# A change to a kernel

A Trainium2 kernel in raw Bass. Each change is traced through the code before it is run; then its result is given, and at the end why.

## The inputs

From the reference program:

~~~python
kernel_name = 'mk_seq_preln_d1_jaxref_r8_4bca52'
_drawn_inputs = setup_inputs
def setup_inputs(seed: int=0):
    np.random.seed(seed)
    _w = jnp.asarray
    def _L0_attn_setup():
        import jax, jax.numpy as jnp
        import numpy as np
        ROPE_BASE = 10000.0
        def _rope_tables(T, head_dim, dtype):
            inv_freq = 1.0 / ROPE_BASE ** (jnp.arange(0, head_dim, 2, dtype=jnp.float32) / head_dim)
            freqs = jnp.arange(T, dtype=jnp.float32)[:, None] * inv_freq[None, :]
            freqs = jnp.repeat(freqs, 2, axis=-1)
            return (jnp.cos(freqs).astype(dtype), jnp.sin(freqs).astype(dtype))
        def _rotate_half(x):
            x = x.reshape(x.shape[:-1] + (-1, 2))
            x1, x2 = (x[..., 0], x[..., 1])
            return jnp.stack((-x2, x1), axis=-1).reshape(x.shape[:-2] + (-1,))
        def _apply_rope(x, cos, sin):
            return x * cos[None, None] + _rotate_half(x) * sin[None, None]
        key = jax.random.key(seed)
        k1, k2, k3 = jax.random.split(key, 3)
        B, T, C = (4, 256, 128)
        x = jax.random.normal(k1, (B, T, C), dtype=jnp.float32)
        W_attn = jax.random.normal(k2, (C, 3 * C), dtype=jnp.float32) * 0.02
        W_proj = jax.random.normal(k3, (C, C), dtype=jnp.float32) * 0.02
        return {'x': x, 'W_attn': W_attn, 'W_proj': W_proj}
    _L0_attn_in = _L0_attn_setup()
    def _L0_ffn_setup():
        import jax, jax.numpy as jnp
        import numpy as np
        from jax.scipy.special import logsumexp
        EPS = 1e-06
        SINKHORN_ITERS = 8
        TEMPERATURE = 1.0
        def sinkhorn(logits):
            t = jnp.log(jnp.clip(logits, EPS)) / TEMPERATURE
            for _ in range(SINKHORN_ITERS):
                t = t - logsumexp(t, axis=-2, keepdims=True)
                t = t - logsumexp(t, axis=-1, keepdims=True)
            return jnp.exp(t)
        key = jax.random.key(seed)
        k1, k2, k3 = jax.random.split(key, 3)
        b, n, d, e, h = (4, 512, 128, 8, 1)
        x = jax.random.normal(k1, (b, n, d), dtype=jnp.float32)
        gate_w = jax.random.normal(k2, (h, d, e), dtype=jnp.float32)
        experts = jax.random.normal(k3, (e, d, d), dtype=jnp.float32) * 0.02
        return {'x': x, 'gate_w': gate_w, 'experts': experts}
    _L0_ffn_in = _L0_ffn_setup()
    _d = {'L0_attn_x': _L0_attn_in['x'], 'L0_attn_W_attn': _L0_attn_in['W_attn'], 'L0_attn_W_proj': _L0_attn_in['W_proj'], 'L0_ffn_gate_w': _L0_ffn_in['gate_w'], 'L0_ffn_experts': _L0_ffn_in['experts']}
    _x0 = _d['L0_attn_x']
    _d['L0_attn_x'] = jax.random.normal(jax.random.fold_in(jax.random.key(seed), 1), (8, 512, 128), dtype=_x0.dtype)
    del _x0
    return _d
def setup_inputs(seed=0):
    import zlib
    import numpy as np
    out = dict(_drawn_inputs(seed))
    spreads = {}
    factors = {'L0_attn_W_attn': 5.65, 'L0_attn_W_proj': 3.685}
    for name, (base, spread) in spreads.items():
        noise = np.random.default_rng([zlib.crc32(name.encode()), seed]).standard_normal(out[name].shape)
        drawn = base * np.exp(spread * noise) if base else spread * noise
        out[name] = jnp.asarray(drawn.astype(out[name].dtype))
    for name, factor in factors.items():
        out[name] = (out[name] * factor).astype(out[name].dtype)
    return out
~~~

## The kernel

This version passes the check below. Parts that the changes do not touch are left out, as marked.

~~~python
import numpy as np
import concourse.bass as bass
from concourse import mybir
from contextlib import ExitStack
F32 = mybir.dt.float32
F16 = mybir.dt.float16
BF16 = mybir.dt.bfloat16
U32 = mybir.dt.uint32
ACT = mybir.ActivationFunctionType
ALU = mybir.AluOpType
AX = mybir.AxisListType
B, T, C = 8, 512, 128
H, HD = 16, 8
E = 8
P = 128
TB = T // P
PAIRS = H // 2
TOPK = T // E
SINKHORN_ITERS = 8
# ... lines 20 to 35 left out
EXTRAS = {(0, 1): "xnT n", (0, 2): "q n", (0, 3): "qs n", (0, 4): "k n", (1, 0): "ks n",
# ... lines 37 to 52 left out
AT = {(i, kb): (c, col) for c, parts in enumerate(CHUNKS) for i, kb, col in parts}
BANK = [0, 1, 2, 0, 1, 2, 0, 1, 2, 1]
BACK = [4, 2, 4, 3, 3, 3, 3, 3, 3, 2]
NZ = 8
ZEROED = {0: 2, 1: 6, 3: 6, 2: 8}
def _shared_bank_order():
    order = []
    for s in range(4):
        for kind, i in STEP:
            if kind == "x" and (s, i) in EXTRAS:
                order.append(EXTRAS[s, i])
            elif kind == "mx":
                order.append(f"mx{s}")
            elif kind == "ot":
                order.append(f"ot{s - 1}" if s > 0 else "ot3 p")
    return order
MISC = _shared_bank_order()
MISC_START = ["xnT n"]
# ... lines 71 to 83 stand in the diff
        self.order = [m.split()[0] for m in order
                      if (prev or not m.endswith("p")) and (nxt or not m.endswith("n"))]
        if order is MISC_START:
            self.base = 0
        elif order is MISC_END:
            self.base = b * len(MISC) + len(MISC_START) - PREV - NEXT
        elif not prev:
            self.base = len(MISC_START)
        else:
            self.base = b * len(MISC) + (len(MISC_START) - PREV)
    def extra(self, s, x):
        name, _, kind = EXTRAS.get((s, x), "").partition(" ")
        return name if (kind == "n" and self.nxt) or (kind == "p" and self.prev) else None
    def misc(self, name):
        return self.base + self.order.index(name)
def build(nc, x_in, w_qkv, w_swap, w_proj, gate_w, experts, rope, tri, ident, small, out):
    ctx = ExitStack()
    with ctx:
        def sb(name, shape, dt=F32):
            return ctx.enter_context(nc.sbuf_tensor(name, shape, dt))
        def sem(name):
            return ctx.enter_context(nc.semaphore(name))
        YS = sb("YS", [P, 22 * E * C])
        taken = [0]
        def arena(shape, dt=F32, keep=P):
            n = int(np.prod(shape[1:]))
            words = n if dt == F32 else n // 2
            v = YS[:, taken[0]:taken[0] + words]
# ... lines 112 to 119 left out
        assert STORED * E * C <= taken[0] <= 22 * E * C
        WQKV = sb("WQKV", [P, 3 * C])
        WSWAP = sb("WSWAP", [P, 2 * C])
        WPROJ = sb("WPROJ", [P, C])
        WGATE = sb("WGATE", [P, E])
        WEXP = sb("WEXP", [P, E, C])
# ... lines 126 to 134 left out
        X = sb("X", [P, B * TB, C])
        LG = sb("LG", [P, B * TB, E])
        VP = [sb(f"VP{i}", [P, TB * VKB]) for i in range(2)]
        XN = sb("XN", [P, TB, C])
# ... lines 139 to 141 left out
        RSTD = sb("RSTD", [P, B * TB])
        SHIFT = sb("SHIFT", [P, B * TB])
# ... lines 144 to 152 left out
        Y = sb("Y", [P, TB, C])
        YT = sb("YT", [P, T])
        XN2 = sb("XN2", [P, TB, C])
# ... lines 156 to 162 left out
        GATES = sb("GATES", [P, TB, B, E])
        SCALED = sb("SCALED", [P, B, TB, E])
        RINV = sb("RINV", [P, B * TB])
        RSC = sb("RSC", [P, B * TB])
        CSUM = sb("CSUM", [P, B, E])
        CSC = sb("CSC", [P, B, E])
        GT = [sb(f"GT{i}", [B * E, T]) for i in range(2)]
        TOPV = [sb(f"TOPV{i}", [B * E, 8]) for i in range(2)]
        TOPI = sb("TOPI", [B * E, TOPK], U32)
        TOPF = sb("TOPF", [B * E, 2, TOPK])
        IT = sb("IT", [P, B * E // 2])
        TOKEN = sb("TOKEN", [P, T], F16)
        OH = [sb(f"OH{i}", [P, T], BF16) for i in range(4)]
        RT = sb("RT", [B * E, T])
        KEY = sb("KEY", [P, TB * B, E])
        KMAX = sb("KMAX", [P, B * TB])
# ... lines 179 to 190 stand in the diff
        ROWP = [ROWB[:, T * i:T * i + T] for i in range(3)]
        PVB = ctx.enter_context(nc.psum_tensor("PVB", [P, T], F32))
        MB = ctx.enter_context(nc.psum_tensor("MB", [P, T], F32))
        MBH = MB[:, :].bitcast(BF16)
        MB4 = MB[:, :].rearrange("p (a c) -> p a c", a=TB)
# ... lines 196 to 202 stand in the diff
        x_first = sem("x_first_loaded")
        x_rest = sem("x_rest_loaded")
        weights = sem("weights_loaded")
        tables = sem("tables_loaded")
        later_weights = sem("later_weights_loaded")
        first_full = sem("first_projections")
        built = sem("constants_built")
        first_turned = sem("first_turned")
        one_rows = sem("one_rows_loaded")
        rows_ready = sem("score_rows_ready")
        row_max = sem("row_max_done")
        nmax_high = sem("minus_max_high")
        nmax_ready = sem("minus_max_ready")
        chunk_ready = sem("score_chunk_ready")
        exp_done = sem("exp_done")
# ... lines 218 to 233 left out
        sink_prod = [sem(f"sinkhorn_product_{h}") for h in range(2)]
        sink_sum = [sem(f"sinkhorn_sum_{h}") for h in range(2)]
        sink_step = [sem(f"sinkhorn_step_{h}") for h in range(2)]
        gt_ready = sem("gates_transposed")
        top_found = sem("top_eight_found")
        top_placed = sem("top_eight_placed")
        top_removed = sem("top_eight_removed")
        topi_ready = sem("top_indices")
        it_ready = sem("indices_transposed")
        onehot = sem("onehot_ready")
        onehot_used = sem("onehot_used")
        w_ready = sem("weights_of_experts")
        xs_ready = [sem("xn2_even_loaded"), sem("xn2_odd_loaded")]
        y_full = sem("expert_outputs")
        y_copied = sem("expert_outputs_copied")
# ... lines 249 to 254 stand in the diff
        block = ctx.enter_context(nc.Block())
# ... lines 256 to 261 stand in the diff
            one(Batch(0, 0, prev=False))
            with eng.Fori(1, B - 2, 2) as i:
                one(Batch(i, 1))
                one(Batch(i + 1, 0))
            one(Batch(B - 1, 1, nxt=False))
        def trip(queue, b, par, w, used):
            queue.wait_ge(part[w], 3 * b + 3)
            if used:
                queue.wait_ge(chunk_ready, 4 * NC * b - 4 * NC)
            sc = scratch[w, par]
            for h in range(2):
                queue.dma_start(sc[h].rearrange("n d a t -> (d a) n t"),
                             PARTS[w][64 * h:64 * h + 64, :, :]).then_inc(stored[w], 16)
            queue.wait_ge(stored[w], 32 * b + 32)
            for h in range(2):
                rows = (QP[par] if w == 0 else KZ[par][h])[:, :, :].rearrange("p a t -> p (a t)")
                for i, n in ((0, 3), (1, 2), (2, 1)):
                    slot = Q_PART.index(i)
                    r = HEAD_ROWS * h + HD * slot
                    if w == 0:
                        src = sc[h, i].rearrange("d a t -> d (a t)")
                        src = bass.AP(tensor=src.tensor, offset=src.offset,
                                      ap=[[0, n]] + [list(x) for x in src.ap])
# ... lines 285 to 288 left out
        def _(sp):
            xv = x_in.rearrange("b (t p) c -> b p t c", p=P)
            Xv = [X[:, TB * b:TB * b + TB, :] for b in range(B)]
            sp.dma_start(Xv[0], xv[0]).then_inc(x_first, 16)
            sp.dma_start(IDF[:, :], ident).then_inc(ident_loaded, 16)
            sp.dma_start(WQKV[:, :], w_qkv).then_inc(weights, 16)
            sp.dma_start(WSWAP[:, :], w_swap).then_inc(weights, 16)
            sp.dma_start(ROPE[:, :, :], rope).then_inc(weights, 16)
            sp.dma_start(TRI[:, :], tri).then_inc(tables, 16)
            sp.dma_start(SMALL[:, :], small).then_inc(tables, 16)
            sp.dma_start(WPROJ[:, :], w_proj).then_inc(later_weights, 16)
            sp.dma_start(WGATE[:, :], gate_w).then_inc(later_weights, 16)
            for b in range(1, B):
                sp.dma_start(Xv[b], xv[b]).then_inc(x_rest, 16)
            sp.dma_start(WEXP[:, :, :], experts.rearrange("e d o -> d e o")).then_inc(later_weights, 16)
            sp.wait_ge(built, 8)
            for i in range(2):
                for h in range(2):
                    r = MAX_ROW + 2 * h
                    sp.dma_start(KZ[i][h][r:r + 2, :, :].rearrange("p a t -> p (a t)"),
                                 ONER[:, :]).then_inc(one_rows, 16)
            trip(sp, 0, 0, 0, False)
            def one(bt):
                if bt.nxt:
                    trip(sp, bt.b + 1, 1 - bt.par, 0, bt.prev)
                    trip(sp, bt.b + 1, 1 - bt.par, 1, bt.prev)
                if bt.prev:
                    save_xn2(bt)
            def save_xn2(bt):
                sp.wait_ge(misc_free, bt.misc("xn2T") + 1)
                sp.dma_start(xn2_dram[bass.ds(bt.b - 1, 1), :, :].rearrange("a p t -> p (a t)"),
                             XN2S[:, :]).then_inc(xn2_saved, 16)
            batches(sp, one)
            def load_xn2(b):
                sp.dma_start(XS[b % 2][:, :], xn2_dram[b]).then_inc(xs_ready[b % 2], 16)
            sp.wait_ge(xn2_saved, 16 * (B - 1))
            load_xn2(0)
            load_xn2(1)
            save_xn2(Batch(B, 0, order=MISC_END))
            for b in range(2, B):
                sp.wait_ge(y_full, TB * (b - 1))
# ... lines 330 to 343 stand in the diff
        def _(pe):
            def misc(bt, name):
                n = bt.misc(name)
                if not isinstance(n, int) or n > 0:
                    pe.wait_ge(misc_free, n)
            def score_rows(b, par, s, u):
                n = 4 * NU * b + NU * s + u
                if s == 0 and u == 0:
                    pe.wait_ge(loaded[0], 96 * b + 96)
                    pe.wait_ge(loaded[1], 96 * b + 96)
                if not isinstance(b, int) or n >= BACK[u]:
                    pe.wait_ge(row_max, n + 1 - BACK[u])
                for qb, i, col in UNITS[u]:
                    pair, keys = 2 * s + i // 2, P * (qb + 1)
                    last = pe.matmul(ROWP[BANK[u]][:, col:col + keys], QP[par][0:ROWS_K, pair, P * qb:keys],
                                     KZ[par][i % 2][0:ROWS_K, pair, 0:keys], start=True, stop=True)
                last.then_inc(rows_ready, 1)
            def chunk(b, par, s, c, bt):
# ... lines 362 to 366 left out
                for i, kb, col in CHUNKS[c]:
                    pair, n = 2 * s + i // 2, T - P * kb
                    last = pe.matmul(CH[BANK[c]][:, col:col + n], KZ[par][i % 2][0:ALL_K, pair, P * kb:P * kb + P],
                                     QP[par][0:ALL_K, pair, P * kb:T], start=True, stop=True)
                last.then_inc(chunk_ready, 1)
            def values(b, par, s, kb):
# ... lines 373 to 375 left out
                for i in range(4):
                    c, col = AT[i, kb]
                    v = VKB * kb + VS * (4 * s + i)
                    last = pe.matmul(PVB[32 * i:32 * i + 32, P * kb:T], VP[par][:, v:v + 32],
# ... lines 380 to 383 left out
            def transposes(src):
                for t in range(TB):
                    last = pe.transpose(MB[:, P * t:P * t + P], src(t), IDF[:, :])
# ... lines 387 to 404 left out
            def project(bt, name, weight):
                misc(bt, name)
                pe.matmul(MB[:, :], weight, XNT[:, :], start=True, stop=True).then_inc(misc_full, 1)
            def q(bt): project(bt, "q", WQKV[:, 0:C])
            def qs(bt): project(bt, "qs", WSWAP[:, 0:C])
            def k(bt): project(bt, "k", WQKV[:, C:2 * C])
            def ks(bt): project(bt, "ks", WSWAP[:, C:2 * C])
            def by_tiles(bt, name, src, weight, n):
                misc(bt, name)
                for t in range(TB):
                    last = pe.matmul(MB[:, n * t:n * t + n], src[:, P * t:P * t + P], weight,
                                     start=True, stop=True)
                last.then_inc(misc_full, 1)
            def v(bt): by_tiles(bt, "v", XNT, WQKV[:, 2 * C:3 * C], C)
# ... lines 419 to 421 left out
            def proj(bt): by_tiles(bt, "proj", YT, WPROJ[:, :], C)
# ... lines 423 to 430 left out
            start = Batch(-1, 1, order=MISC_START)
# ... lines 432 to 434 left out
            for w, bank in zip((WQKV[:, 0:C], WSWAP[:, 0:C], WQKV[:, C:2 * C], WSWAP[:, C:2 * C]), FIRSTB):
                pe.matmul(bank, w, XNT[:, :], start=True, stop=True).then_inc(first_full, 1)
            for t in range(TB):
                last = pe.matmul(FIRSTB[4][:, C * t:C * t + C], XNT[:, P * t:P * t + P], WQKV[:, 2 * C:3 * C],
# ... lines 439 to 445 left out
            def one(bt):
                b, par = bt.b, bt.par
                for s in range(4):
# ... lines 449 to 451 left out
                    for kind, i in STEP:
                        if kind == "u" and has_next:
                            score_rows(nb, npar, ns, i)
                        elif kind == "mx":
                            max_rows(bt, b, s)
                        elif kind == "c":
                            chunk(b, par, s, i, bt)
                        elif kind == "w" and has_values:
                            chunk(vb, vpar, vs, i, bt)
                        elif kind == "v" and has_values:
                            values(vb, vpar, vs, i)
                        elif kind == "ot" and has_values:
                            out_transposed(bt, vb, vs, f"ot{vs}")
                        elif kind == "x" and bt.extra(s, i):
                            extras[bt.extra(s, i)](bt)
# ... lines 467 to 485 stand in the diff
                if half == 1:
                    last.then_inc(y_full, 1)
            step = [0]
            def experts_next(halves):
                for _ in range(halves):
                    experts_of(step[0] // 2, step[0] % 2)
                    step[0] += 1
            for kind, i in STEP:
                if kind == "w":
                    chunk(B - 1, 1, 3, i, end)
                elif kind == "v":
                    values(B - 1, 1, 3, i)
            experts_next(1)
            out_transposed(end, B - 1, 3, "ot3")
            y_transposed(end)
            experts_next(1)
            proj(end)
            experts_next(2 * DENSE_END - 2)
            xn2_transposed(end)
            logits(end)
            for i in range(SINKHORN_ITERS):
                for h in range(2):
                    pe.wait_ge(sink_prod[h], i + 1)
                    pe.matmul(SUMS[h][:, 0:TB * B * E // 2], ONES[:, :], PROD[:, h, :, :].rearrange("p t c -> p (t c)"),
                              start=True, stop=True).then_inc(sink_sum[h], 1)
                    experts_next(1)
            for h in range(2):
                pe.wait_ge(sink_prod[h], SINKHORN_ITERS + 1)
            for t in range(TB):
# ... lines 515 to 521 stand in the diff
            pe.sem_inc(onehot_used, 4)
            for j in range(B * E // 2):
# ... lines 524 to 534 stand in the diff
                act.wait_ge(misc_full, bt.misc(name) + 1)
                act.activation(dst, src, ACT.Copy).then_inc(misc_free, 1)
            def xn_taken(bt): take(bt, "xnT", XNT[:, :], MB[:, :])
            def v_taken(bt):
                dst = VP[1 - bt.par][:, :].rearrange("p (t v) -> p t v", t=TB)[:, :, 0:H * VS]
                act.wait_ge(misc_full, bt.misc("v") + 1)
                spread_v(dst, MB4).then_inc(misc_free, 1)
            def spread_v(dst, src):
                for t in range(TB):
                    last = act.activation(dst[:, t].rearrange("p (h d) -> p h d", d=VS)[:, :, 0:HD],
                                          src[:, t].rearrange("p (h d) -> p h d", d=HD), ACT.Copy)
                return last
            def normalize_x(b):
                for t in range(TB):
                    tile = bass.ds(TB * b + t, 1)
                    last = act.activation(XN[:, t, :], X[:, tile, :].rearrange("p a c -> p (a c)"), ACT.Identity,
                                          scale=RSTD[:, tile], bias=SHIFT[:, tile])
                last.then_inc(xn_ready, 1)
            def normalize_x2(b):
                act.wait_ge(ln2_rstd, b + 1)
                for t in range(TB):
                    last = act.activation(XN2[:, t, :], X[:, bass.ds(TB * b + t, 1), :].rearrange("p a c -> p (a c)"),
                                          ACT.Identity, scale=RSTD2[:, t:t + 1], bias=SHIFT2[:, t:t + 1])
                last.then_inc(xn2_ready, 1)
            def y_taken(bt): take(bt, "yT", YT[:, :], MB[:, :])
            def xn2_taken(bt):
                if not isinstance(bt.b, int) or bt.b > 1:
                    act.wait_ge(xn2_saved, 16 * bt.b - 16)
                take(bt, "xn2T", XN2S[:, :], MB[:, :])
            def cut(b, w, i):
# ... lines 565 to 567 left out
                act.activation(PARTS[w][:, i, :], RES[w][:, :], ACT.Copy).then_inc(part[w], 1)
            def exps(b, s, c):
# ... lines 570 to 572 left out
                act.activation(PT[s % 2][:, c, :], CH[BANK[c]], ACT.Exp).then_inc(exp_done, 1)
# ... lines 574 to 576 left out
            def values_taken(b, s):
                act.wait_ge(pv_done, 4 * b + s + 1)
                act.activation(OT[:, :], PVB[:, :], ACT.Copy).then_inc(pv_copied, 1)
            extras = {"xnT": xn_taken, "v": v_taken, "yT": y_taken, "xn2T": xn2_taken}
            start = Batch(-1, 1, order=MISC_START)
# ... lines 582 to 587 left out
            def one(bt):
                for s in range(4):
                    vb, vs = (bt.b, s - 1) if s > 0 else (bt.b - 1, 3)
                    for kind, i in STEP:
                        if kind == "c":
                            exps(bt.b, s, i)
                        elif kind == "w" and (s > 0 or bt.prev):
                            exps(vb, vs, i)
                        elif kind == "mx":
                            max_rows_taken(bt, bt.par, s)
                        elif (kind, i) == ("v", LAST_V) and (s > 0 or bt.prev):
                            values_taken(vb, vs)
                        elif kind == "x" and bt.extra(s, i) in extras:
# ... lines 601 to 604 left out
                            normalize_x(bt.b + 1)
                        if bt.prev and (s, kind, i) == NORMALIZE2:
                            normalize_x2(bt.b - 1)
            act.wait_ge(ln_rstd, 2)
            batches(act, one)
            end = Batch(B, 0, order=MISC_END)
            def copy_outputs(n):
                act.wait_ge(y_full, n + 1)
                act.activation(YS[:, E * C * n:E * C * n + E * C], EXPB[n % 2], ACT.Copy).then_inc(y_copied, 1)
            exps(B - 1, 3, 8)
            exps(B - 1, 3, 9)
            values_taken(B - 1, 3)
            y_taken(end)
            copy_outputs(0)
            normalize_x2(B - 1)
            copy_outputs(1)
# ... lines 621 to 634 stand in the diff
            pool.memset(ONES[:, :], 1.0).then_inc(built, 1)
            def rstd(n, stats, mv, dst, shift, done):
                pool.wait_ge(stats, n)
                pool.nop(nofuse=True)
                pool.tensor_scalar(dst, mv[:, :, 1], LN_EPS, None, ALU.add)
                pool.tensor_scalar(shift, mv[:, :, 0], -1.0, None, ALU.mult)
                pool.drain()
                pool.tensor_tensor(dst, dst, NHALF[:, 0:dst.shape[1]], ALU.pow)
                pool.drain()
                pool.tensor_tensor(shift, shift, dst, ALU.mult).then_inc(done, 1)
            def rotate(bt, w):
                b = bt.b + 1
                pool.wait_ge(misc_free, bt.misc(("qs", "ks")[w]) + 1)
                if not (isinstance(b, int) and b == 0):
                    pool.wait_ge(part[w], 3 * b)
                pool.tensor_tensor(RES[w][:, :], TC[:, :], TS[:, :], ALU.add).then_inc(resid[w], 1)
# ... lines 651 to 653 left out
            def causal(b, s, z):
# ... lines 655 to 659 left out
                else:
                    cols = [col // P for _, _, col in CHUNKS[c]]
# ... lines 662 to 668 left out
            rstd(2, ln_stats, MV[:, TB:], RSTD[:, TB:], SHIFT[:, TB:], ln_rstd)
            def one(bt):
                for s in range(4):
                    for kind, i in STEP:
                        vb, vs = (bt.b, s - 1) if s > 0 else (bt.b - 1, 3)
                        if kind == "c" and (i >= 4 or i % 2 == 1):
                            causal(bt.b, s, i - 2 if i >= 4 else i // 2)
                        if kind == "w" and (s > 0 or bt.prev):
                            causal(vb, vs, i - 2)
                        if bt.nxt and (s, kind, i) in ROTATE:
                            rotate(bt, ROTATE[s, kind, i])
                        if bt.nxt and (s, kind, i) in SUBTRACT:
                            subtract(bt.b + 1, *SUBTRACT[s, kind, i])
                        if bt.prev and (s, kind, i) == RSTD2_AT:
                            rstd(bt.b, ln2_stats, MV2, RSTD2[:, :], SHIFT2[:, :], ln2_rstd)
            batches(pool, one)
# ... lines 685 to 701 stand in the diff
            dve.memset(KZ[1][0][:, :, :].rearrange("p a t -> p (a t)").bitcast(U32), 0).then_inc(built, 1)
            def tile_of(b, t):
                return X[:, bass.ds(4 * b + t, 1), :].rearrange("p a c -> p (a c)")
            def statistics(tiles, st, mv, done):
                for t, x in enumerate(tiles):
                    dve.bn_stats(out=st[:, t, :], in_=x)
                dve.drain()
                for t in range(len(tiles)):
                    last = dve.bn_aggr(out=mv[:, t, :], in_=st[:, t, :])
                last.then_inc(done, 1)
            def cut(b, w, i):
                dve.wait_ge(resid[w], 3 * b + i + 1)
                if i == 0:
                    dve.wait_ge(stored[w], 32 * b)
                dve.tensor_copy(PARTS[w][:, i, :], RES[w][:, :]).then_inc(part[w], 1)
            def turn(bt, name, i, w, dst):
                b = bt.b + 1
                if i % 2 == 0:
                    if w == 1:
                        dve.wait_ge(resid[0], 3 * b + 1)
                    elif not (isinstance(b, int) and b == 0):
                        dve.wait_ge(resid[1], 3 * b - 2)
                dve.wait_ge(misc_full, bt.misc(name) + 1)
                dve.tensor_tensor(dst[:, :], MB[:, :], ROPE[:, i, :], ALU.mult).then_inc(misc_free, 1)
            def row_maxima(b, s, u):
                dve.wait_ge(rows_ready, 4 * NU * b + NU * s + u + 1)
                dve.nop(nofuse=True)
                for qb, i, col in UNITS[u]:
                    n = P * (qb + 1)
                    last = dve.tensor_tensor_reduce(out=JUNK[BANK[u]][:, col:col + n], in0=ROWP[BANK[u]][:, col:col + n],
                                                    in1=TRI[:, T - n:T], scale=1.0, scalar=-3e38,
                                                    op0=ALU.add, op1=ALU.max,
                                                    accum_out=MX[s % 2][:, 4 * qb + i:4 * qb + i + 1])
                last.then_inc(row_max, 1)
            def minus_max(b, s, half):
                mx = MX[s % 2][:, :].rearrange("p (a h) -> p a h", h=2)
                if half == 0:
                    dve.wait_ge(row_max, NU * (4 * b + s + 1))
                    dve.tensor_scalar(NMX[:, :, :, 0], mx, -1.0, None, ALU.mult).then_inc(nmax_high, 1)
                else:
                    dve.wait_ge(nmax_high, 4 * b + s + 1)
                    dve.scalar_tensor_tensor(out=NMX[:, :, :, 1], in0=mx, scalar=-1.0, in1=NMX[:, :, :, 0],
                                             op0=ALU.mult, op1=ALU.subtract).then_inc(nmax_ready, 1)
            def out_taken(bt, s):
                o = MB[:, :].rearrange("p (t i r) -> p t i r", t=TB, i=4)
# ... lines 747 to 749 left out
                dve.drain()
                dve.tensor_tensor(y, o[:, :, :, 0:HD], RSUM[:, :, :].unsqueeze(3).to_broadcast([P, TB, 4, HD]),
                                  ALU.mult).then_inc(misc_free, 1)
            def add_attention(bt):
                dve.wait_ge(misc_full, bt.misc("proj") + 1)
                xt = X[:, bass.ds(4 * (bt.b - 1), TB), :].rearrange("p t c -> p (t c)")
                dve.tensor_tensor(xt, MB[:, :], xt, ALU.add).then_inc(misc_free, 1)
# ... lines 757 to 761 left out
            def clip_logits(bt):
                dve.wait_ge(misc_full, bt.misc("logits") + 1)
                dve.tensor_scalar(LG[:, bass.ds(4 * (bt.b - 1), TB), :].rearrange("p t e -> p (t e)"),
                                  MB[:, 0:TB * E], CLIP_EPS, None, ALU.max).then_inc(misc_free, 1)
# ... lines 766 to 769 left out
            statistics([X[:, t, :] for t in range(TB)], ST[:, 0:TB], MV[:, 0:TB], ln_stats)
            dve.wait_ge(ln_rstd, 1)
            for t in range(TB):
                last = dve.tensor_scalar(XN[:, t, :], X[:, t, :], MV[:, t, 0:1], RSTD[:, t:t + 1], ALU.subtract, ALU.mult)
# ... lines 774 to 779 left out
            def first_turn(i):
# ... lines 781 to 783 left out
                last = dve.tensor_tensor((TC, TS)[i % 2][:, :], FIRSTB[i], ROPE[:, i, :], ALU.mult)
                if i % 2 == 1:
                    last.then_inc(first_turned, 1)
            def first_sum(w):
                dve.wait_ge(first_turned, w + 1)
                dve.tensor_tensor(RES[w][:, :], TC[:, :], TS[:, :], ALU.add).then_inc(resid[w], 1)
# ... lines 790 to 815 left out
            statistics([X[:, t, :] for t in range(TB, B * TB)], ST[:, TB:], MV[:, TB:], ln_stats)
            for u in range(NU):
                row_maxima(0, 0, u)
            def one(bt):
                b, par = bt.b, bt.par
                for s in range(4):
                    nb, npar, ns = (b, par, s + 1) if s < 3 else (b + 1, 1 - par, 0)
                    has_next, has_values = s < 3 or bt.nxt, s > 0 or bt.prev
                    for kind, i in STEP:
                        if kind == "u" and has_next:
                            row_maxima(nb, ns, i)
                        elif kind == "n":
                            minus_max(b, s, i)
                        elif kind == "ot" and has_values:
                            out_taken(bt, (s - 1) % 4)
                        elif kind == "x" and bt.extra(s, i) in extras:
# ... lines 832 to 837 left out
            end = Batch(B, 0, order=MISC_END)
# ... lines 839 to 842 left out
            dve.drain()
# ... lines 844 to 854 left out
            dve.tensor_reduce(out=RSC[:, :], in_=LG[:, :, :], axis=AX.X, op=ALU.max)
            dve.drain()
            dve.reciprocal(RINV[:, :], RSC[:, :])
            dve.drain()
            dve.tensor_tensor(KT[:, :, :, :], lg4, per_token(RINV), ALU.mult)
            dve.drain()
            for h in range(2):
                kt, _, prod, _, rsc, _ = halves(h)
                dve.tensor_tensor(prod, kt, rows(rsc), ALU.mult).then_inc(sink_prod[h], 1)
            def rescale(i, h, steps, last=False):
                kt, scaled, prod, rinv, rsc, csc = halves(h)
                csum = CSUM[:, B // 2 * h:B // 2 * h + B // 2, :]
                gates = GATES[:, :, B // 2 * h:B // 2 * h + B // 2, :].rearrange("p t b e -> p b t e")
                for step in steps:
                    if step == 0:
                        dve.wait_ge(sink_sum[h], i + 1)
                        blocks = SUMS[h][:, 0:TB * B * E // 2].rearrange("p (t b e) -> p b e t", t=TB, e=E)
                        dve.tensor_reduce(out=csum, in_=blocks, axis=AX.X, op=ALU.add).then_inc(sink_step[h], 1)
                    elif step == 1:
                        dve.wait_ge(sink_step[h], 5 * i + 1)
                        dve.reciprocal(csc, csum).then_inc(sink_step[h], 1)
                    elif step == 2:
                        dve.wait_ge(sink_step[h], 5 * i + 2)
                        dve.tensor_tensor(scaled, kt, csc.unsqueeze(2).to_broadcast([P, B // 2, TB, E]),
                                          ALU.mult).then_inc(sink_step[h], 1)
                    elif step == 3:
                        dve.wait_ge(sink_step[h], 5 * i + 3)
                        dve.tensor_reduce(out=rinv, in_=scaled.rearrange("p b t e -> p (b t) e"),
                                          axis=AX.X, op=ALU.add).then_inc(sink_step[h], 1)
                    elif step == 4:
                        dve.wait_ge(sink_step[h], 5 * i + 4)
                        dve.reciprocal(rsc, rinv).then_inc(sink_step[h], 1)
                    else:
                        dve.wait_ge(sink_step[h], 5 * i + 5)
                        dve.tensor_tensor(gates if last else prod, scaled if last else kt, rows(rsc),
                                          ALU.mult).then_inc(sink_prod[h], 1)
            def half_steps(i, last=False):
                for step in range(3):
                    rescale(i, 0, [step])
                    rescale(i - 1, 1, [step + 3])
                rescale(i, 0, [3, 4, 5], last)
                rescale(i, 1, [0, 1, 2])
            rescale(0, 0, range(6))
            rescale(0, 1, range(3))
            with dve.Fori(1, SINKHORN_ITERS - 1) as i:
# ... lines 900 to 905 stand in the diff
            ROUNDS = TOPK // 8
            for r in range(ROUNDS):
                if r > 0:
                    dve.wait_ge(top_removed, r)
                dve.max(out=TOPV[r % 2][:, :], in_=GT[r % 2][:, :]).then_inc(top_found, 1)
                dve.wait_ge(top_found, r + 1)
                if r < ROUNDS - 1:
                    if r > 0:
                        dve.wait_ge(top_placed, r)
                    dve.match_replace(out=GT[1 - r % 2][:, :], in_to_replace=TOPV[r % 2][:, :], in_values=GT[r % 2][:, :],
                                      imm_value=-1.0).then_inc(top_removed, 1)
                dve.max_index(out=TOPI[:, 8 * r:8 * r + 8], in_max=TOPV[r % 2][:, :], in_values=GT[r % 2][:, :]
                              ).then_inc(top_placed, 1)
            dve.wait_ge(top_placed, ROUNDS)
            dve.tensor_copy(TOPF[:, 0, :], TOPI[:, :])
            dve.tensor_copy(TOPF[:, 1, :], TOPI[:, :]).then_inc(topi_ready, 1)
            dve.wait_ge(it_ready, 1)
            for half in range(2):
                dve.tensor_copy(IT[64 * half:64 * half + 64, :],
                                MB[64 * half:64 * half + 64, 0:B * E].rearrange("p (c h) -> p c h", h=2)[:, :, half])
            dve.drain()
            with dve.Fori(0, B) as b:
                for e2 in range(E // 2):
                    dve.wait_ge(onehot_used, 4 * b + e2 + 1)
                    dve.tensor_scalar(OH[e2][:, :], TOKEN[:, :], IT[:, bass.ds(4 * b + e2, 1)], None,
                                      ALU.is_equal).then_inc(onehot, 1)
            dve.wait_ge(onehot_used, 4 + 4 * B)
            dve.tensor_copy(RT[:, :], ROWP[2][0:B * E, :]).then_inc(rt_ready, 1)
            dve.wait_ge(ranks_turned, 1)
# ... lines 935 to 944 stand in the diff
                              ALU.is_equal)
            dve.drain()
# ... lines 947 to 971 stand in the diff
    cols = ((2 * pair + half) * HD + d).reshape(-1)
    swap = ((2 * pair + half) * HD + (d ^ 1)).reshape(-1)
    inv = (np.float32(1.0) / np.float32(10000.0) ** (np.arange(0, HD, 2, dtype=np.float32) / np.float32(HD)))
    freqs = np.arange(T, dtype=np.float32)[:, None] * inv.astype(np.float32)[None, :]
    cos, sin = np.cos(freqs).astype(np.float32), np.sin(freqs).astype(np.float32)
    dd = d.reshape(-1)
    c = cos[:, dd // 2].T
    s = sin[:, dd // 2].T * np.where(dd % 2 == 0, -1.0, 1.0)[:, None].astype(np.float32)
    scale = np.float32(1.0) / np.sqrt(np.float32(HD))
    rope = np.stack([c * scale, s * scale, c, s], axis=1).astype(np.float32)
    tri = np.zeros((P, T), np.float32)
    q, k = np.meshgrid(np.arange(P), np.arange(P), indexing="ij")
    tri[:, T - P:] = np.where(k > q, np.float32(-3e38), np.float32(0))
    small = np.zeros((P, T + 2 * B * E - 2 + E), np.float32)
    small[:, 0:T] = np.arange(T)
# ... lines 987 to 991 left out
def kernel(L0_attn_x, L0_attn_W_attn, L0_attn_W_proj, L0_ffn_gate_w, L0_ffn_experts):
# ... lines 993 to 996 left out
    arrays = {
        "x": np.ascontiguousarray(L0_attn_x),
        "w_qkv": np.ascontiguousarray(np.concatenate([w[:, cols], w[:, C + cols], w[:, 2 * C:]], axis=1)),
        "w_swap": np.ascontiguousarray(np.concatenate([w[:, swap], w[:, C + swap]], axis=1)),
# ... lines 1001 to 1012 left out
~~~

## The check

Each version is built for the chip and then run in the instruction-level simulator with its race detector on. The run must end, and the outputs must be finite and agree with the reference within bounds. A version can fail by a data race, a semaphore race, a deadlock, NaN or inf, wrong values, a read of memory that it has not written, or a refusal by the build. The simulator fills memory that was never written with NaN and refuses most reads of bytes that still belong to an earlier tile.

## Change 1, to the kernel above

~~~diff
--- before.py
+++ after.py
@@ -71,13 +71,25 @@
 MISC_END = ["ot3 p", "yT p", "proj p", "xn2T p", "logits p"]
 PREV = sum(m.endswith("p") for m in MISC)
 NEXT = sum(m.endswith("n") for m in MISC)
-DIRECT = 5
-STORED = DIRECT * TB
-SHARE = [[3], [3], [3], [2, 3], [2, 3]]
-OTHERS = [[t for t in range(TB) if t not in own] for own in SHARE]
+STORED = 11
+NT = B * TB
+CHOSEN = list(range(STORED, NT)) + [STORED - 1]
+KEPT = list(range(STORED - 1))
 DENSE_END, DENSE_SINK = 3, SINKHORN_ITERS
-def by_now(b):
-    return sum(map(len, SHARE[:b + 1])), sum(map(len, OTHERS[:b + 1]))
+DENSE_TOP, DENSE_GAP = 7, 7
+EARLY = 12
+def finishing():
+    order, left = [("chosen", j) for j in range(EARLY)], list(range(EARLY, len(CHOSEN)))
+    for first in range(0, len(KEPT), 2):
+        order.append(("pair", KEPT[first:first + 2]))
+        order += [("chosen", left.pop(0)) for _ in range(2) if left]
+    return order + [("chosen", j) for j in left]
+FINISH = finishing()
+PLACE = {n: i for i, (kind, of) in enumerate(FINISH) for n in (of if kind == "pair" else [CHOSEN[of]])}
+LAST_STEP = [max(PLACE[TB * b + t] for t in range(TB)) for b in range(B)]
+def done_by(i):
+    so_far = FINISH[:i + 1]
+    return (sum(kind == "chosen" for kind, _ in so_far), sum(len(of) for kind, of in so_far if kind == "pair"))
 class Batch:
     def __init__(self, b, par, prev=True, nxt=True, order=MISC):
         self.b, self.par, self.prev, self.nxt = b, par, prev, nxt
@@ -179,12 +191,14 @@
         HARD = sb("HARD", [P, B * TB, E])
         OPEN = sb("OPEN", [P, TB * B, E])
         W = sb("W", [P, TB * B * E])
+        CAND = sb("CAND", [P, TB * B * E])
+        WON = sb("WON", [P, B * TB])
         XS = [sb(f"XS{i}", [P, T]) for i in range(2)]
         WY = [YS[:, E * C * n:E * C * n + E * C].rearrange("p (e c) -> p e c", e=E)
               for n in (STORED, STORED + 1)]
+        YSEL = YS[:, E * C * (STORED + 2):E * C * (STORED + 2) + C * len(CHOSEN)]
         SUM4 = sb("SUM4", [P, 4, C])
         SUM2 = sb("SUM2", [P, 2, C])
-        SUM1 = sb("SUM1", [P, C])
         CHB = ctx.enter_context(nc.psum_tensor("CHB", [P, 3 * T], F32))
         ROWB = ctx.enter_context(nc.psum_tensor("ROWB", [P, 3 * T], F32))
         CH = [CHB[:, T * i:T * i + T] for i in range(3)]
@@ -196,7 +210,6 @@
         SUMS = (MB, PVB)
         FIRSTB = ROWP + CH[0:2]
         EXPB = [CHB[:, 0:2 * T], ROWB[:, 0:2 * T]]
-        DIRECTB = [(CH[0], CH[1]), (ROWP[0], ROWP[1]), (CH[2], PVB[:, :]), (ROWP[2], MB[:, :])]
         xn2_dram = nc.dram_tensor("xn2_scratch", [B, P, T], F32, kind="Internal").ap()
         scratch = nc.dram_tensor("parts_scratch", [2, 2, 2, 3, HD, PAIRS, T], BF16, kind="Internal").ap()
         ident_loaded = sem("ident_loaded")
@@ -249,6 +262,8 @@
         rt_ready = sem("ranks_in_sbuf")
         ranks_turned = sem("ranks_turned")
         chain = sem("weighted_sum_step")
+        cand_ready = sem("candidates_known")
+        finished = sem("tile_finished")
         weighted = sem("tile_weighted")
         folded = sem("tile_folded")
         out_saved = sem("out_saved")
@@ -256,6 +271,9 @@
         def weight(b, t, e):
             i = B * E * t + E * b + e
             return W[:, i:i + 1]
+        def candidate(n, e):
+            i = B * E * (n % TB) + E * (n // TB) + e
+            return CAND[:, i:i + 1]
         def outputs(n, e):
             return YS[:, C * (E * n + e):C * (E * n + e) + C]
         def batches(eng, one):
@@ -330,14 +348,11 @@
                 if b == B - 1:
                     sp.wait_ge(xn2_saved, 16 * B)
                 load_xn2(b)
-            for b in list(range(DIRECT, B)) + list(range(DIRECT)):
-                if b >= DIRECT:
-                    sp.wait_ge(chain, TB * E * (b - DIRECT + 1))
-                else:
-                    own, others = by_now(b)
-                    own = min(own + own % 2, by_now(DIRECT - 1)[0])
-                    sp.wait_ge(chain, TB * E * (B - DIRECT) + E * own)
-                    sp.wait_ge(folded, 4 * others)
+            for b in sorted(range(B), key=lambda b: LAST_STEP[b]):
+                chosen, kept = done_by(LAST_STEP[b])
+                sp.wait_ge(finished, chosen)
+                if kept:
+                    sp.wait_ge(chain, E * kept)
                 sp.dma_start(out[b].rearrange("(t p) c -> p t c", p=P), X[:, TB * b:TB * b + TB, :]).then_inc(out_saved, 16)
             sp.wait_ge(out_saved, 16 * B)
         @block.tensor
@@ -467,19 +482,15 @@
             batches(pe, one)
             end = Batch(B, 0, order=MISC_END)
             def buffer(n, half):
-                if n < STORED:
-                    return EXPB[n % 2][:, T * half:T * half + T]
-                return DIRECTB[n % 4][half]
+                return EXPB[n % 2][:, T * half:T * half + T]
             def experts_of(n, half):
                 b, t = n // TB, n % TB
                 if half == 0:
                     pe.wait_ge(xs_ready[b % 2], 16 * (b // 2 + 1))
-                    if 2 <= n < STORED + 2:
+                    if n >= STORED + 2:
+                        pe.wait_ge(weighted, n - 1 - STORED)
+                    elif n >= 2:
                         pe.wait_ge(y_copied, n - 1)
-                    elif n == STORED + 3:
-                        pe.wait_ge(w_ready, 1)
-                    elif n >= STORED + 4:
-                        pe.wait_ge(chain, E * 2 * ((n - STORED - 4) // 2 + 1))
                 last = pe.matmul(buffer(n, half), XS[b % 2][:, P * t:P * t + P],
                                  WEXP[:, 4 * half:4 * half + 4, :].rearrange("p e o -> p (e o)"),
                                  start=True, stop=True)
@@ -515,7 +526,7 @@
                 last = pe.transpose(CH[2][0:B * E, P * t:P * t + P],
                                     GATES[:, t, :, :].rearrange("p b e -> p (b e)"), IDF[:, :])
             last.then_inc(gt_ready, 1)
-            experts_next(2 * (STORED - DENSE_END - DENSE_SINK))
+            experts_next(2 * DENSE_TOP)
             pe.wait_ge(topi_ready, 1)
             pe.transpose(MB[:, 0:B * E], TOPF[:, :, :].rearrange("p a j -> p (a j)"),
                          IDF[0:B * E, 0:B * E]).then_inc(it_ready, 1)
@@ -524,11 +535,13 @@
                 pe.wait_ge(onehot, j + 1)
                 last = pe.matmul(ROWP[2][0:B * E, :], RANKC[:, MID - 2 * j:MID - 2 * j + B * E], OH[j % 4][:, :],
                                  start=(j == 0), stop=(j == B * E // 2 - 1)).then_inc(onehot_used, 1)
+                if j % DENSE_GAP == DENSE_GAP - 1:
+                    experts_next(1)
             pe.wait_ge(rt_ready, 1)
             for t in range(TB):
                 last = pe.transpose(MB[:, B * E * t:B * E * t + B * E], RT[:, P * t:P * t + P], IDF[0:B * E, 0:B * E])
             last.then_inc(ranks_turned, 1)
-            experts_next(2 * (B * TB - STORED))
+            experts_next(2 * NT - step[0])
         @block.scalar
         def _(act):
             def take(bt, name, dst, src):
@@ -621,14 +634,18 @@
             xn2_taken(end)
             for n in range(2, STORED):
                 copy_outputs(n)
-            act.wait_ge(w_ready, 1)
-            order = [(b, t) for b in range(DIRECT) for t in OTHERS[b]]
-            for j, (b, t) in enumerate(order):
+            act.wait_ge(cand_ready, 1)
+            def choose(j, n):
                 if j >= 2:
-                    act.wait_ge(folded, 4 * (j - 2) + 1)
+                    act.wait_ge(folded, 3 * (j - 2) + 1)
+                if n >= STORED:
+                    act.wait_ge(y_full, n + 1)
                 for e in range(E):
-                    last = act.activation(WY[j % 2][:, e, :], outputs(TB * b + t, e), ACT.Copy, scale=weight(b, t, e))
+                    y = EXPB[n % 2][:, C * e:C * e + C] if n >= STORED else outputs(n, e)
+                    last = act.activation(WY[j % 2][:, e, :], y, ACT.Copy, scale=candidate(n, e))
                 last.then_inc(weighted, 1)
+            for j, n in enumerate(CHOSEN):
+                choose(j, n)
         @block.gpsimd
         def _(pool):
             pool.memset(NHALF[:, :], -0.5)
@@ -685,17 +702,13 @@
             causal(B - 1, 3, 6)
             causal(B - 1, 3, 7)
             rstd(B, ln2_stats, MV2, RSTD2[:, :], SHIFT2[:, :], ln2_rstd)
-            order = [(b, t) for b in range(DIRECT) for t in OTHERS[b]]
-            for j, (b, t) in enumerate(order):
-                x = X[:, TB * b + t, :]
+            for j in range(len(CHOSEN)):
                 pool.wait_ge(weighted, j + 1)
                 pool.tensor_tensor(SUM4[:, :, :], WY[j % 2][:, 0:4, :], WY[j % 2][:, 4:8, :], ALU.add).then_inc(folded, 1)
-                pool.wait_ge(folded, 4 * j + 1)
+                pool.wait_ge(folded, 3 * j + 1)
                 pool.tensor_tensor(SUM2[:, :, :], SUM4[:, 0:2, :], SUM4[:, 2:4, :], ALU.add).then_inc(folded, 1)
-                pool.wait_ge(folded, 4 * j + 2)
-                pool.tensor_tensor(SUM1[:, :], SUM2[:, 0, :], SUM2[:, 1, :], ALU.add).then_inc(folded, 1)
-                pool.wait_ge(folded, 4 * j + 3)
-                pool.tensor_tensor(x, SUM1[:, :], x, ALU.add).then_inc(folded, 1)
+                pool.wait_ge(folded, 3 * j + 2)
+                pool.tensor_tensor(YSEL[:, C * j:C * j + C], SUM2[:, 0, :], SUM2[:, 1, :], ALU.add).then_inc(folded, 1)
         @block.vector
         def _(dve):
             dve.memset(KZ[0][0][:, :, :].rearrange("p a t -> p (a t)").bitcast(U32), 0).then_inc(built, 1)
@@ -900,6 +913,10 @@
                 half_steps(i)
             half_steps(SINKHORN_ITERS - 1, True)
             rescale(SINKHORN_ITERS - 1, 1, [3, 4, 5], True)
+            for h in range(2):
+                dve.wait_ge(sink_prod[h], SINKHORN_ITERS + 1)
+            dve.tensor_scalar(CAND[:, :], GATES[:, :, :, :].rearrange("p t b e -> p (t b e)"), 0.5, None,
+                              ALU.is_gt).then_inc(cand_ready, 1)
             dve.wait_ge(gt_ready, 1)
             dve.tensor_copy(GT[0][:, :], CH[2][0:B * E, :])
             dve.drain()
@@ -935,10 +952,10 @@
             numbers = SMALL[:, T + 2 * B * E - 2:T + 2 * B * E - 2 + E].unsqueeze(1).to_broadcast([P, TB * B, E])
             dve.scalar_tensor_tensor(out=KEY[:, :, :], in0=MB[:, 0:TB * B * E].rearrange("p (t e) -> p t e", e=E),
                                      scalar=float(E), in1=numbers, op0=ALU.mult, op1=ALU.add)
-            dve.tensor_scalar(OPEN[:, :, :], GATES[:, :, :, :].rearrange("p t b e -> p (t b) e"), 0.5, None, ALU.is_gt)
             dve.drain()
             dve.tensor_reduce(out=KMAX[:, :], in_=KEY[:, :, :], axis=AX.X, op=ALU.max)
-            dve.scalar_tensor_tensor(out=OPEN[:, :, :], in0=KEY[:, :, :], scalar=float(E), in1=OPEN[:, :, :],
+            dve.scalar_tensor_tensor(out=OPEN[:, :, :], in0=KEY[:, :, :], scalar=float(E),
+                                     in1=CAND[:, :].rearrange("p (t e) -> p t e", e=E),
                                      op0=ALU.is_ge, op1=ALU.mult)
             dve.drain()
             dve.tensor_tensor(HARD[:, :, :], KEY[:, :, :], KMAX[:, :].unsqueeze(2).to_broadcast([P, TB * B, E]),
@@ -947,25 +964,30 @@
             dve.tensor_tensor(W[:, :], HARD[:, :, :].rearrange("p t e -> p (t e)"),
                               OPEN[:, :, :].rearrange("p t e -> p (t e)"), ALU.mult).then_inc(w_ready, 1)
             dve.drain()
-            own = [(b, t) for b in range(DIRECT) for t in SHARE[b]]
-            direct = [(b, t) for b in range(DIRECT, B) for t in range(TB)]
-            tiles = direct + own
+            dve.tensor_reduce(out=WON[:, :], in_=W[:, :].rearrange("p (t e) -> p t e", e=E), axis=AX.X, op=ALU.max)
+            dve.drain()
             done = 0
-            for first in range(0, len(tiles), 2):
-                pair = tiles[first:first + 2]
+            def add_chosen(j):
+                n = CHOSEN[j]
+                i = B * (n % TB) + n // TB
+                dve.wait_ge(folded, 3 * j + 3)
+                dve.scalar_tensor_tensor(out=X[:, n, :], in0=YSEL[:, C * j:C * j + C], scalar=WON[:, i:i + 1],
+                                         in1=X[:, n, :], op0=ALU.mult, op1=ALU.add).then_inc(finished, 1)
+            def add_kept(pair, done):
+                dve.wait_ge(y_copied, max(pair) + 1)
                 for e in range(E):
-                    for b, t in pair:
-                        n, x = TB * b + t, X[:, TB * b + t, :]
+                    for n in pair:
                         if e > 0:
                             dve.wait_ge(chain, done - len(pair) + 1)
-                        elif b >= DIRECT:
-                            dve.wait_ge(y_full, n + 1)
-                        else:
-                            dve.wait_ge(y_copied, n + 1)
-                        y = outputs(n, e) if b < DIRECT else DIRECTB[n % 4][e // 4][:, C * (e % 4):C * (e % 4) + C]
-                        dve.scalar_tensor_tensor(out=x, in0=y, scalar=weight(b, t, e), in1=x,
-                                                 op0=ALU.mult, op1=ALU.add).then_inc(chain, 1)
+                        dve.scalar_tensor_tensor(out=X[:, n, :], in0=outputs(n, e), scalar=weight(n // TB, n % TB, e),
+                                                 in1=X[:, n, :], op0=ALU.mult, op1=ALU.add).then_inc(chain, 1)
                         done += 1
+                return done
+            for kind, i in FINISH:
+                if kind == "chosen":
+                    add_chosen(i)
+                else:
+                    done = add_kept(i, done)
 _OUT = (B, T, C)
 def _layout():
     half, d, pair = np.meshgrid(np.arange(2), np.arange(HD), np.arange(PAIRS), indexing="ij")
~~~

### Trace

1. Hunks in order.
- Constants: STORED goes 20→11. CHOSEN, KEPT, FINISH, PLACE, LAST_STEP and done_by replace DIRECT, SHARE and OTHERS.
- Buffers: adds CAND [128,256] and WON [128,32], and removes SUM1. WY moves to YS slots 11 and 12; YSEL starts at slot 13. DIRECTB goes.
- Semaphores `cand_ready` and `finished`; helper `candidate`.
- SP: output order and waits on `finished` and `chain`.
- PE: buffer() uses EXPB only, waits on `weighted`, and interleaves experts in the one-hot loop.
- ACT: `choose`, reading PSUM or slots, scaled by CAND.
- Pool: three adds per tile into YSEL.
- DVE: CAND made early, OPEN taken from CAND, WON, `add_chosen`, `add_kept`.

2. Host lists. NT=32. CHOSEN is tiles 11..31 for j=0..20 and tile 10 for j=21. KEPT is 0..9. FINISH has j=0..11 at places 0..11. Then come pair (0,1) at 12, j=12,13 at 13,14, pair (2,3) at 15, j=14,15 at 16,17, pair (4,5) at 18, j=16,17 at 19,20, pair (6,7) at 21, j=18,19 at 22,23, pair (8,9) at 24, and j=20,21 at 25,26. All 32 tiles appear once.

3. YS space. WY takes words 11264..13311. YSEL takes 13312..16127 (22·128=2816 words), inside 22528. Kept outputs end at slot 10, word 11263, so nothing overlaps. Could these slots hold live arena data? The earlier version wrote outputs 11..15 over every word of them, during the Sinkhorn phase. The new ACT write to slot 11 follows both `y_full` 12 and `cand_ready`. Pool's first YSEL write needs `weighted` 1, hence the same two. `cand_ready` stands behind the Sinkhorn products, so behind the logits of all batches. The arena layout is in left-out lines, but the printed order leaves no attention consumer pending on those words. The assert's lower bound only became easier. SBUF grows by 1024+128−512=640 bytes per partition, which is small.

4. PE expert counts. Halves: 1+1+(2·3−2=4)=6, then 8·2=16, giving 22, so tiles 0..10 are issued by the end of Sinkhorn. `experts_next(2 * DENSE_TOP)` issues 11..17. In the one-hot loop `j % 7 == 6` holds at j=6,13,20,27: four halves, tiles 18 and 19. The last call has 64−40=24 halves, tiles 20..31. Complete.

5. EXPB reuse. n=2..12 wait `y_copied >= n-1`; n=12 waits for 11, which is the copy of tile 10 out of EXPB[0] and the final value of that semaphore. n=13 waits `weighted >= 1`, meaning j=0 (tile 11) has left EXPB[1]. n=20 waits 8: j=7 is tile 18, same parity. n=31 waits 19: j=18 is tile 29. The increment is on the eighth activation of an in-order ACT queue, so both banks have been read. Every bank is free before its overwrite.

6. Other PSUM banks. EXPB covers CHB banks 0,1 and ROWB banks 0,1. GT's transpose sits in CH[2], the rank accumulation in ROWP[2], the rest in MB and PVB. Do interleaved `start=True` matmuls disturb the open ROWP[2] group? The Trainium skill's PSUM page limits the clear to the output's own 2 KiB bank, so they do not. DVE's reads of CH[2], ROWP[2] and MB share no bank with ACT's EXPB reads.

7. Deadlock question. PE at n=13 sits before `wait_ge(topi_ready, 1)` and needs ACT. ACT needs `cand_ready`, which DVE posts before `wait_ge(gt_ready, 1)`, using its own `sink_prod` count: 1+8=9, equal to SINKHORN_ITERS+1. ACT for j=4 needs `folded >= 7`. Pool needs only `weighted` and `folded`. So up to tile 17 the ring PE→ACT→Pool does not need the top-k on DVE. n=18 inside the one-hot loop needs `weighted` 6, from the same ring. SP loads of batches 2..7 wait `y_full` 4..24 and precede all output waits; tile 28 needs load 7, which needs `y_full` 24, from tiles up to 23. No cycle.

8. ACT to Pool. choose(j) waits `folded >= 3*(j-2)+1`: j=2 waits 1, j=3 waits 4, j=21 waits 58. Each is the first add of j−2, the only reader of WY[j%2]. Pool per tile gives 3j+1, 3j+2, 3j+3. SUM4 is rewritten in j+1 after the third add was held by 3j+2, so its reader SUM2 was complete. SUM2 is rewritten after `folded >= 3(j+1)+1`, which counts the YSEL add that read it. One engine increments, so the counts are unambiguous.

9. ACT reads tile 10 from slot 10 at j=21 without waiting on `y_copied`. PE's tile 12 waited `y_copied` 11, and ACT at j=1 waited `y_full` 13, so the write is complete by transitivity.

10. CAND. Index 64·t+8·b+e from GATES [P,TB,B,E] matches `candidate`: tile 23 is t=3,b=5, base 232. Both GATES halves are complete at count 9. ACT waits on `cand_ready`; nobody rewrites CAND. DVE's later read in OPEN follows many of its own drains. The view "p (t e)" gives [P,32,8], matching KEY. Copy with a [P,1] scale and a PSUM input is a legal ACT form; 4-byte scalars throughout.

11. Arithmetic. Before, a tile added Σ W_e·y_e with W=HARD·(KEY≥8)·CAND. Now a chosen tile adds WON·Σ CAND_e·y_e with WON=max W. Are these equal if a token has two candidates? The last Sinkhorn step is `scaled * rows(rsc)`, where rsc is the reciprocal of the sum over e, so a row sums to one and two entries over 0.5 do not fit. If W is one somewhere, it is at the only candidate; otherwise WON is 0. Equal, with one nonzero term in the fold.

12. WON index: 8·(n%4)+n//4 matches the t-major view of W; tile 31 gives 31. Drains stand between W, the reduce and the first scalar use.

13. DVE finish. add_chosen(j) waits `folded` 3j+3: 3 for the first, 66 for the last, Pool's total. Pool does not touch X any more, and each chosen tile is written once here. add_kept: the first pair at e=1 waits `chain` 1, then 2; the second pair starts with done=16 and its e=1 waits 17. That is exactly the previous term of the same tile. `y_copied` waits are 2,4,...,10, all reached. The chain total is 80.

14. SP outputs. LAST_STEP: b0 15, b1 21, b2 26, b3 4, b4 8, b5 13, b6 19, b7 25. b3 waits `finished` 5 (j=0..4, tiles 11..15). b5 waits 13 and `chain` 16. b0 waits 14 and 32, covering tiles 0..3. b1 waits 64. b2 waits 22 and 80, covering 8,9,10,11. Each DMA follows its last writer. `w_ready` has lost its ACT and PE waiters: DVE alone reads W now, after a drain.

15. Weighing. The riskiest new access is PE overwriting an EXPB buffer that ACT reads directly; `pe.wait_ge(weighted, n - 1 - STORED)` closes it. The second is PE stalling inside the one-hot loop, harmless because ACT and Pool finish the tiles it waits for without top-k. What remains is unseen: arena contents and any use of removed names in omitted lines. The forecast is a pass.

Verdict before the run: it passes the check (chance of passing: 89 in 100).

### Result

The version passed the check.

## Why change 1 passed

A near version failed with a data race:

~~~text
RaceCondition: Single-core race (core 0)
READ(GATES) without proper synchronization with prior op WRITE(GATES) which is DVE instruction #1459, but this READ is only synchronized with DVE instructions through #1458.
Prior Instruction I-5801 : DVE TensorTensor wait:S[sinkhorn_step_1]>=40 out=[dt.float32@GATES_set+32:[[256, 128], [8, 4], [64, 4], [1, 8]]] in=[dt.float32@SCALED_set+128:[[256, 128], [1, 128]], dt.float32@RSC_set+16:[[32, 128], [1, 16], [0, 8]]] op=AluOpType.mult  update:S[sinkhorn_product_1]++1
[cut]
~~~

From that version to this one:

~~~diff
--- before.py
+++ after.py
@@ -914,4 +914,6 @@
             half_steps(SINKHORN_ITERS - 1, True)
             rescale(SINKHORN_ITERS - 1, 1, [3, 4, 5], True)
+            for h in range(2):
+                dve.wait_ge(sink_prod[h], SINKHORN_ITERS + 1)
             dve.tensor_scalar(CAND[:, :], GATES[:, :, :, :].rearrange("p t b e -> p (t b e)"), 0.5, None,
                               ALU.is_gt).then_inc(cand_ready, 1)
~~~

The new CAND comparison reads all of GATES on DVE, right after DVE itself wrote it. The last writer is step 5 of `rescale(SINKHORN_ITERS - 1, 1, [3, 4, 5], True)`, which fills the half-1 columns and increments `sink_prod[1]`.

Issue order does not make that read safe. The Trainium skill's VectorE page says the pipeline DRAIN does not protect a same-engine read-after-write, and that a semaphore does. The kept line is `dve.wait_ge(sink_prod[h], SINKHORN_ITERS + 1)` for both halves. Each semaphore gets one increment before the iterations and one for each of eight iterations, so 9 arrives only when that half's GATES write is complete.

The near version lacks just this loop. Its message names the pair's writer: DVE instruction #1459, `out=[dt.float32@GATES_set+32...`, updating `sinkhorn_product_1`, with the read synchronized only through #1458. The wait it carries, `sinkhorn_step_1` at 40, is 5·7+5 and covers its input, not its own output. The reader is likely the CAND `tensor_scalar`, since the printed difference stands directly before it.

Elsewhere, EXPB reuse is held by `pe.wait_ge(weighted, n - 1 - STORED)`, and slot reuse by the `folded` waits.

The trace in hindsight. The forecast was right. Steps 7 and 10 decided it: they counted `sink_prod` to 9 and took both GATES halves as complete there. They used the wait for deadlock and completeness, and never asked what DVE program order alone would leave open, so the deciding hazard was closed without being named; step 15 ranked EXPB reuse highest.

Step 3 is false in "during the Sinkhorn phase": before the change, 6+16=22 halves had issued tiles 0..10 by then, and tiles 11..15 came from the 18 halves after `gt_ready`.

Steps 3 and 15 rested on left-out lines for the arena and removed names. The pass settles those doubts for the simulator; a chip run is not run.

To carry over. When a DVE instruction is added straight after the DVE instruction that writes its input, look for a semaphore wait or explicit drain covering that exact last write, for every half it reads; a wait on the writer's own inputs does not count.
